# Two residual layers of group normalization and convolution on feature maps

A Trainium2 kernel in raw Bass, and a series of changes to it. Each change is traced through the code, then its result is given.

The kernel takes 16 units of two channel groups, one group in each half of the 128 partitions, through layer X (a per-channel 5x5 kernel merged from `w1`, `w3`, `w5` and `alpha`) and layer Y (a shared 3x3 kernel with a bias), with Y two units behind X. The DVE gathers statistics and adds convolution results back into `xt`, a ring of six units; the scalar engine normalizes into the fp16 tensors `gn_hi`, and Pool, helped by the DVE, makes the remainders `gn_lo`. The PE multiplies banded weights with both parts into `ps`, and `edge` adds the rows that cross a half, which SP carries through DRAM scratch into `halo`. SP and the scalar queue load `x` and store `out`. Counting semaphores alone order the engines and the DMAs.

## The inputs

The reference program's inputs, by name, type and shape:

~~~text
x: float32 [4, 96, 128, 128]
L0_conv_w1: float32 [96, 1, 1, 1]
L0_conv_w3: float32 [96, 1, 3, 3]
L0_conv_w5: float32 [96, 1, 5, 5]
L0_conv_alpha: float32 [4]
L1_conv_w: float32 [1, 1, 3, 3]
L1_conv_b: float32 [1]
~~~

## The kernel

This version passes the check below.

~~~python
import concourse.bass as bass
from concourse import mybir
from contextlib import ExitStack
def preact_conv_stack(nc: bass.Bass, x: bass.AP, w1: bass.AP, w3: bass.AP, w5: bass.AP, alpha: bass.AP,
                      w_b: bass.AP, b_b: bass.AP, out: bass.AP):
    fp32 = mybir.dt.float32
    fp16 = mybir.dt.float16
    bf16 = mybir.dt.bfloat16
    i32 = mybir.dt.int32
    ALU = mybir.AluOpType
    ACT = mybir.ActivationFunctionType
    AX = mybir.AxisListType
    NB, C, H, W = x.shape
    GROUPS = 32
    CG = C // GROUPS
    NU = GROUPS // 2
    P = H
    R = H // 2
    K5 = 5
    PAD = K5 // 2
    WP = W + 2 * PAD
    NM = 2 * K5
    TOEP = 2 * R - 1
    NK = C + 1
    GN_EPS = 1e-5
    SUB = CG * W
    ROW = NB * CG * WP
    EDGE = ROW - 2 * PAD
    HX, HY, HBIAS = 60, 18, 32
    HROWS = (HX, HBIAS + 3)
    FAR = (2, 1)
    TAPS = (range(K5), range(1, K5 - 1))
    NX = 6
    NF = 4
    G_SCALE = 256.0
    W_SCALE = 2.0 ** 14
    ONE = 2.0 ** 15
    X, Y = 0, 1
    LO, HI = slice(0, R), slice(R, P)
    HALVES = (LO, HI)
    ctx = ExitStack()
    with ctx:
        def sb(name, shape, dt=fp32):
            return ctx.enter_context(nc.sbuf_tensor(name, shape, dt))
        def sem(name):
            return ctx.enter_context(nc.semaphore(name))
        diag_dram = nc.dram_tensor("diag_scratch", [NK, TOEP * NM], fp16, kind="Internal").ap()
        edge_dram = [nc.dram_tensor(f"edge_scratch{s}", [2, 2, 2, 2, FAR[s], ROW], fp16, kind="Internal").ap() for s in (X, Y)]
        tap_dram = [nc.dram_tensor(f"tap_scratch{s}", [2, 2, 2, 2 * FAR[s] * len(TAPS[s]), ROW], fp16, kind="Internal").ap()
                    for s in (X, Y)]
        k_w1 = sb("k_w1", [NK, 1])
        k_w3 = sb("k_w3", [NK, 3, 3])
        k_w5 = sb("k_w5", [NK, K5, K5])
        k_alpha = sb("k_alpha", [NK, 4])
        k_b = sb("k_b", [NK, 1])
        kern = sb("kern", [NK, K5, K5])
        k_mid = sb("k_mid", [NK, 1])
        k_max = sb("k_max", [NK, 1])
        k_min = sb("k_min", [NK, 1])
        k_abs = sb("k_abs", [NK, 1])
        k_pow = sb("k_pow", [NK, 1])
        k_inv = sb("k_inv", [NK, 1])
        k_bias = sb("k_bias", [NK, 3])
        k_rest2 = sb("k_rest2", [NK, 2])
        k_unscale = sb("k_unscale", [NK, R], bf16)
        diag = sb("diag", [NK, TOEP, NM], fp16)
        ident = sb("ident", [NK, NK], fp16)
        identb = sb("identb", [NK, NK], bf16)
        pick_x = sb("pick_x", [NK, 4, R], fp16)
        pick_y = sb("pick_y", [NK, 3, R], fp16)
        unscale = sb("unscale", [P, NU * CG + 1])
        ones_mean = sb("ones_mean", [P, R])
        ones_var = sb("ones_var", [P, R])
        eps_t = sb("eps_t", [P, 1])
        warm = sb("warm", [P, 1])
        halo_w = [sb("halo_wX", [P, NU * CG, 2, R], fp16), sb("halo_wY", [P, 2, R], fp16)]
        band3_raw = sb("band3_raw", [P, R * NM], fp16)
        band3 = sb("band3", [P, R * NM], fp16)
        band_raw = sb("band_raw", [P, 2, CG, R * NM], fp16)
        band5 = sb("band5", [P, 2, CG, R * NM], fp16)
        xt = sb("xt", [P, NX, NB, CG, 2, W])
        gn_f = [sb(f"gn_f{s}", [P, NF, CG, 2, W]) for s in "XY"]
        gn = [sb(f"gn{s}", [P, 2, 2, 2, NB, CG, WP], fp16) for s in "XY"]
        gn_hi = [t[:, :, 0, :, :, :, :] for t in gn]
        gn_lo = [t[:, :, 1, :, :, :, :] for t in gn]
        halo = [sb(f"halo{s}", [P, 2, NB, CG, WP], fp16) for s in "XY"]
        stats = sb("stats", [P, 2, NB, 2, 6])
        var = sb("var", [P, 2 * NB])
        var_eps = sb("var_eps", [P, 2 * NB])
        std = sb("std", [P, 2 * NB])
        newton = sb("newton", [P, 2 * NB])
        g_mul = sb("g_mul", [P, 2, 2 * NB])
        g_add = sb("g_add", [P, 2, 2 * NB])
        ps = ctx.enter_context(nc.psum_tensor("ps", [P, CG, 2, 4 * W], fp32))
        ps_s = ctx.enter_context(nc.psum_tensor("ps_s", [P, 4 * W], fp32))
        ps_t = ctx.enter_context(nc.psum_tensor("ps_t", [P, 4 * W], fp32))
        mean = ps_t[:, 0:2 * NB]
        dev = ps_t[:, 32:32 + 8 * NB]
        r0 = ps_t[:, 96:96 + 2 * NB]
        k_in = sem("k_in")
        k_rest = sem("k_rest")
        diag_zero = sem("diag_zero")
        ident_ready = sem("ident_ready")
        picks_zero = sem("picks_zero")
        halo_w_zero = sem("halo_w_zero")
        halo_ones = sem("halo_ones")
        k_step = sem("k_step")
        picks_ready = sem("picks_ready")
        halo_w_made = sem("halo_w_made")
        halo_w_ready = sem("halo_w_ready")
        k_first_out = sem("k_first_out")
        k_out = sem("k_out")
        const_ready = sem("const_ready")
        pads_zero = sem("pads_zero")
        flipped = sem("flipped")
        band3_in = sem("band3_in")
        flip3_done = sem("flip3_done")
        x_first_in = [sem(f"x_first_in{b}") for b in range(NB)]
        x_in = [sem(f"x_in{r}") for r in range(NX)]
        band_in = [sem(f"band_in{p}") for p in range(2)]
        stored = [sem(f"stored{r}") for r in range(NX)]
        edges_landed = [sem(f"edges_landed{s}") for s in "XY"]
        edges_spread_out = [sem(f"edges_spread_out{s}") for s in "XY"]
        halo_in = [[sem(f"halo_in{s}{p}") for p in range(2)] for s in "XY"]
        conv_done = [sem("conv1_done"), sem("conv2_done")]
        evac_done = [sem("evac1_done"), sem("evac2_done")]
        stats_done = sem("stats_done")
        mean_done = sem("mean_done")
        dev_done = sem("dev_done")
        var_done = sem("var_done")
        var_read = sem("var_read")
        std_done = sem("std_done")
        norm_step = sem("norm_step")
        affine_ready = sem("affine_ready")
        hi_done = [sem(f"hi_done{s}") for s in "XY"]
        f_done = [sem(f"f_done{s}") for s in "XY"]
        lo_split_done = [sem(f"lo_split_done{s}") for s in "XY"]
        lo_done = [sem(f"lo_done{s}") for s in "XY"]
        NORM_OPS = 9
        WARM_UP = 11
        LAST = NU - 1
        LAG = 2
        PERIODS = NU + LAG
        block = ctx.enter_context(nc.Block())
        def x_landed(n):
            return 128 * (n // NX + 1) - (128 if n % NX == 0 else 0)
        def halo_landed(n):
            return 64 * (n // 2 + 1)
        def split(s, i):
            return (s, i) in ((X, 0), (Y, LAST))
        def edges_out(eng, s, i):
            p = i % 2
            pitch = gn[s][0:1, 0, 0, 0, 0, 0, :].ap[0][0]
            eng.wait_ge(lo_done[s], NB * (i + 1))
            if split(s, i):
                eng.wait_ge(lo_split_done[s], 2)
            eng.wait_ge(hi_done[s], NB * (i + 1))
            for side in range(2):
                if s == X:
                    for g in range(2):
                        row = R * g + (0, R - 2)[side]
                        src = gn[s][row:row + 2, p, :, 1 - side, :, :, :].rearrange("r h b c w -> r h (b c w)")
                        eng.dma_start(edge_dram[s][p, g, :, side, :, :].rearrange("h r e -> r h e"), src).then_inc(edges_landed[s], 16)
                else:
                    row = (0, R - 1)[side]
                    src = gn[s][row:row + 1, p, :, 1 - side, :, :, :]
                    eng.dma_start(edge_dram[s][p, :, :, side, 0, :],
                                  bass.AP(src.tensor, src.offset, [[R * pitch, 2], [2 * ROW, 2], [1, ROW]]))\
                       .then_inc(edges_landed[s], 16)
        def edges_spread(eng, s, i):
            p = i % 2
            taps = TAPS[s]
            eng.wait_ge(edges_landed[s], (64, 32)[s] * (i + 1))
            src = edge_dram[s][p, 0, 0, 0, 0:1, :]
            dst = tap_dram[s][p, 0, 0, 0:1, :]
            rows = 8 * FAR[s]
            eng.dma_start(bass.AP(dst.tensor, dst.offset, [[len(taps) * ROW, rows], [ROW, len(taps)], [1, EDGE]]),
                          bass.AP(src.tensor, src.offset + taps[0], [[ROW, rows], [1, len(taps)], [1, EDGE]]))\
               .then_inc(edges_spread_out[s], 16)
        def edges_in(eng, s, i):
            p = i % 2
            n = 2 * FAR[s] * len(TAPS[s])
            eng.wait_ge(edges_spread_out[s], 16 * (i + 1))
            if i >= 2:
                eng.wait_ge(conv_done[s], 4 * CG * (i - 1))
            for g in range(2):
                eng.dma_start(halo[s][R * g:R * g + 2 * n, p, :, :, :].rearrange("r b c w -> r (b c w)")[:, 0:EDGE],
                              tap_dram[s][p, g, :, :, 0:EDGE].rearrange("h r e -> (h r) e")).then_inc(halo_in[s][p], 16)
                eng.dma_start(halo[s][R * g + 2 * n:R * g + 3 * n, p, :, :, :].rearrange("r b c w -> r (b c w)")[:, 0:EDGE],
                              tap_dram[s][p, g, 0, :, 0:EDGE]).then_inc(halo_in[s][p], 16)
        def load_x(eng, n, b, done):
            for g in range(2):
                c = 2 * CG * n + CG * g
                eng.dma_start(xt[HALVES[g], n % NX, b, :, :, :].rearrange("p c e w -> p (c e) w"),
                              x[b, c:c + CG, :, :].rearrange("c (e p) w -> p (c e) w", e=2)).then_inc(done, 16)
        def store(eng, n, b):
            for g in range(2):
                c = 2 * CG * n + CG * g
                eng.dma_start(out[b, c:c + CG, :, :].rearrange("c (e p) w -> p (c e) w", e=2),
                              xt[HALVES[g], n % NX, b, :, :, :].rearrange("p c e w -> p (c e) w"))\
                   .then_inc(stored[n % NX], 16)
        @block.sync
        def _(sp):
            with nc.allow_non_contiguous_dma(reason="a few small weights"):
                sp.dma_start(k_w1[0:C, :], w1.rearrange("c a h w -> c (a h w)")).then_inc(k_in, 16)
                sp.dma_start(k_w5[0:C, :, :], w5.rearrange("c a h w -> c (a h) w")).then_inc(k_in, 16)
                sp.dma_start(k_w3[C:NK, :, :], w_b.rearrange("c a h w -> c (a h) w")).then_inc(k_in, 16)
                sp.dma_start(k_b[C:NK, :], b_b.rearrange("(a n) -> a n", a=1)).then_inc(k_in, 16)
            for b in range(2, NB):
                load_x(sp, 0, b, x_first_in[b])
            def load_band(k):
                for g in range(2):
                    rows = diag_dram[2 * CG * k + CG * g:2 * CG * k + CG * g + 1, :]
                    sp.dma_start(band_raw[HALVES[g], k % 2, :, :],
                                 bass.AP(rows.tensor, rows.offset, [[NM, R], [TOEP * NM, CG], [1, R * NM]]))\
                      .then_inc(band_in[k % 2], 16)
            sp.wait_ge(k_step, 14)
            sp.dma_start(diag_dram[0:2 * CG, :], diag[0:2 * CG, :, :].rearrange("k d m -> k (d m)")).then_inc(k_first_out, 16)
            sp.dma_start(diag_dram[2 * CG:NK, :], diag[2 * CG:NK, :, :].rearrange("k d m -> k (d m)")).then_inc(k_out, 16)
            sp.wait_ge(k_first_out, 16)
            load_band(0)
            sp.wait_ge(k_out, 16)
            shared = diag_dram[C:NK, :]
            for rows in HALVES:
                sp.dma_start(band3_raw[rows, :], bass.AP(shared.tensor, shared.offset, [[NM, R], [1, R * NM]]))\
                  .then_inc(band3_in, 16)
            load_band(1)
            for b in range(NB):
                load_x(sp, 2, b, x_in[2])
            edges_out(sp, X, 0)
            edges_spread(sp, X, 0)
            edges_in(sp, X, 0)
            sp.wait_ge(halo_ones, 1)
            def store_part(n, batches):
                if n >= 0:
                    sp.wait_ge(evac_done[Y], CG * (n + 1))
                    for b in batches:
                        store(sp, n, b)
            def load_part(n, batches):
                if 3 <= n < NU:
                    if n >= NX:
                        sp.wait_ge(stored[n % NX], 128 * (n // NX))
                    for b in batches:
                        load_x(sp, n, b, x_in[n % NX])
            for j in range(PERIODS):
                y = j - LAG
                if y >= 0:
                    edges_out(sp, Y, y)
                if j < NU:
                    store_part(j - 3, (0, 1))
                if y >= 0:
                    edges_spread(sp, Y, y)
                if j < NU:
                    store_part(j - 3, (2, 3))
                if y >= 0:
                    edges_in(sp, Y, y)
                if j >= NU:
                    store_part(j - 3, range(NB))
                if j + 2 < NU:
                    sp.wait_ge(flipped, j + 1)
                    load_band(j + 2)
                load_part(j + 3, (0, 1))
                if j + 1 < NU:
                    edges_out(sp, X, j + 1)
                load_part(j + 3, (2,))
                if j + 1 < NU:
                    edges_spread(sp, X, j + 1)
                load_part(j + 3, (3,))
                if j + 1 < NU:
                    edges_in(sp, X, j + 1)
            store_part(LAST, (0, 1))
            for r in range(NX):
                sp.wait_ge(stored[r], 128 * ((LAST - r) // NX + 1))
        @block.tensor
        def _(pe):
            def tiles(s, c, weights, moving, first, last):
                for half in range(2):
                    for rows in HALVES:
                        to = rows if half == 0 else (HI if rows == LO else LO)
                        mm = nc.tensor.matmul(ps[to, c, half, :], weights(rows, half), moving(rows, half),
                                              start=first, stop=last)
                        if last:
                            mm.then_inc(conv_done[s], 1)
            def conv(s, i, c):
                p = i % 2
                taps = TAPS[s]
                parts = [(t, m, gn_hi[s]) for t in taps for m in (t, K5 + t)] + [(t, t, gn_lo[s]) for t in taps]
                if c == 0:
                    pe.wait_ge(hi_done[s], NB * (i + 1))
                    if s == X:
                        pe.wait_ge(flipped, i + 1)
                    elif i == 0:
                        pe.wait_ge(flip3_done, 1)
                if s == X and i >= 3:
                    pe.wait_ge(evac_done[Y], CG * (i - 3) + c + 1)
                elif s == X and i >= 1:
                    pe.wait_ge(evac_done[X], CG * (i - 1) + c + 1)
                elif s == Y:
                    pe.wait_ge(evac_done[X], CG * min(i + LAG, LAST) + c + 1)
                    if i + LAG > LAST:
                        pe.wait_ge(evac_done[Y], CG * (i - 1) + c + 1)
                for n, (t, m, src) in enumerate(parts):
                    if c == 0 and src is gn_lo[s] and t == taps[0]:
                        pe.wait_ge(lo_done[s], NB * (i + 1))
                        if split(s, i):
                            pe.wait_ge(lo_split_done[s], 2)
                    def band(rows, half):
                        return band5[rows, p, c, m::NM] if s == X else band3[rows, m::NM]
                    tiles(s, c, band, lambda rows, half: src[rows, p, half, :, c, t:t + W], n == 0, False)
            def edge(s, i, c):
                if c == 0:
                    pe.wait_ge(halo_in[s][i % 2], halo_landed(i))
                def used(rows):
                    return slice(rows.start, rows.start + HROWS[s])
                tiles(s, c, lambda rows, half: halo_w[s][used(rows), CG * i + c, half, :] if s == X else halo_w[s][used(rows), half, :],
                      lambda rows, half: halo[s][used(rows), i % 2, :, c, 0:W], False, True)
            def mean_product(n):
                if n > 0:
                    pe.wait_ge(var_read, n)
                pe.wait_ge(stats_done, n + 1)
                for rows in HALVES:
                    nc.tensor.matmul(ps_s[rows, 0:8 * NB], ones_mean[rows, :],
                                     stats[rows, :, :, :, :].rearrange("h s b e (d t) -> h (s b e d) t", d=2)[:, :, 1],
                                     start=True, stop=True).then_inc(mean_done, 1)
            def var_product(n):
                pe.wait_ge(dev_done, n + 1)
                for rows in HALVES:
                    nc.tensor.matmul(ps_s[rows, 0:24 * NB], ones_var[rows, :],
                                     stats[rows, :, :, :, :].rearrange("h s b e t -> h (s b e t)"),
                                     start=True, stop=True).then_inc(var_done, 1)
            def halo_weights():
                pe.wait_ge(ident_ready, 3)
                pe.wait_ge(picks_ready, 9)
                for g, rows in enumerate(HALVES):
                    def of_half(t):
                        return t[:, 0:C].rearrange("k (a g c) -> k a g c", g=2, c=CG)[:, :, g, :]
                    for q in range(4):
                        nc.tensor.matmul(ps[rows, 2, 1, 64 * q:64 * q + NU * CG], pick_x[:, q, :], of_half(ident),
                                         start=True, stop=True)
                    for q in range(3):
                        nc.tensor.matmul(ps[rows, 2, 1, 256 + 4 * q:257 + 4 * q], pick_y[:, q, :], ident[:, C:NK],
                                         start=True, stop=True)
                    nc.tensor.matmul(ps[rows, 2, 1, 320:320 + NU * CG], k_unscale[:, :], of_half(identb),
                                     start=True, stop=True)
                    nc.tensor.matmul(ps[rows, 2, 1, 320 + NU * CG:321 + NU * CG], k_unscale[:, :], identb[:, C:NK],
                                     start=True, stop=True).then_inc(halo_w_made, 1)
            pe.wait_ge(const_ready, 3)
            for _ in range(WARM_UP):
                nc.tensor.matmul(ps[LO, 2, 0, 0:R], ones_mean[LO, :], ones_mean[LO, :], start=True, stop=True)
            mean_product(0)
            var_product(0)
            pe.wait_ge(pads_zero, 8)
            def whole(s, i, c):
                conv(s, i, c)
                edge(s, i, c)
            for i in range(PERIODS):
                if i == 0:
                    conv(X, i, 0)
                    halo_weights()
                    conv(X, i, 1)
                    mean_product(1)
                    pe.wait_ge(halo_w_ready, 9)
                    conv(X, i, 2)
                    var_product(1)
                    for c in range(CG):
                        edge(X, i, c)
                elif i < NU:
                    for c in range(CG):
                        whole(X, i, c)
                if i < LAG:
                    mean_product(i + 2)
                    var_product(i + 2)
                else:
                    conv(Y, i - LAG, 0)
                    conv(Y, i - LAG, 1)
                    edge(Y, i - LAG, 0)
                    if i < NU:
                        mean_product(i + 2)
                    conv(Y, i - LAG, 2)
                    edge(Y, i - LAG, 1)
                    if i < NU:
                        var_product(i + 2)
                    edge(Y, i - LAG, 2)
        @block.scalar
        def _(act):
            with nc.allow_non_contiguous_dma(reason="a few small weights"):
                act.dma_start(k_w3[0:C, :, :], w3.rearrange("c a h w -> c (a h) w")).then_inc(k_in, 16)
                act.dma_start(k_alpha[0:C, :], alpha.rearrange("(a n) -> a n", a=1).to_broadcast([C, 4])).then_inc(k_in, 16)
            for b in range(2):
                load_x(act, 0, b, x_first_in[b])
            for b in range(NB):
                load_x(act, 1, b, x_in[1])
            act.wait_ge(const_ready, 3)
            nc.scalar.activation(warm[:, :], eps_t[:, :], ACT.Sqrt)
            def root(n):
                act.wait_ge(norm_step, NORM_OPS * n + 4)
                nc.scalar.activation(std[:, :], var[:, :], ACT.Sqrt, bias=eps_t[:, 0:1]).then_inc(std_done, 1)
            def normalize(s, i, n, at, both=True):
                act.wait_ge(affine_ready, n + 1)
                if i == 0:
                    act.wait_ge(pads_zero, 8)
                if i >= 2:
                    act.wait_ge(conv_done[s], 4 * CG * (i - 1))
                for b in range(NB):
                    k = NB * i + b
                    by = dict(bias=g_add[:, n % 2, at + b:at + b + 1], scale=g_mul[:, n % 2, at + b:at + b + 1])
                    src = xt[:, i % NX, b, :, :, :]
                    if both:
                        if k >= NF:
                            act.wait_ge(lo_done[s], k - NF + 1)
                        if s == X and i == 1 and b == 0:
                            act.wait_ge(lo_split_done[X], 2)
                        nc.scalar.activation(gn_f[s][:, k % NF, :, :, :], src, ACT.Identity, **by)
                    nc.scalar.activation(gn_hi[s][:, i % 2, :, b, :, PAD:PAD + W].rearrange("p e c w -> p c e w"), src,
                                         ACT.Identity, **by).then_inc(hi_done[s], 1)
            def halo_weights():
                act.wait_ge(halo_w_made, 2)
                act.wait_ge(halo_w_zero, 1)
                nc.scalar.copy(unscale[:, :], ps[:, 2, 1, 320:321 + NU * CG]).then_inc(halo_w_ready, 1)
                made = ps[:, 2, 1, 0:256].rearrange("p (q n) -> p n q", q=4)
                for q in range(4):
                    nc.scalar.copy(halo_w[X][:, :, (1, 1, 0, 0)[q], (0, 1, R - 2, R - 1)[q]], made[:, 0:NU * CG, q])\
                      .then_inc(halo_w_ready, 1)
                for q, half, at in ((0, 1, slice(0, 1)), (2, 1, slice(1, R)), (1, 0, slice(R - 1, R)), (2, 0, slice(0, R - 1))):
                    nc.scalar.copy(halo_w[Y][:, half, at], ps[:, 2, 1, 256 + 4 * q:257 + 4 * q].to_broadcast([P, at.stop - at.start]))\
                      .then_inc(halo_w_ready, 1)
            root(0)
            normalize(X, 0, 0, 0, False)
            halo_weights()
            root(1)
            normalize(X, 1, 1, 0)
            for j in range(1, NU + 1):
                root(j + 1)
                if j + 1 < NU:
                    normalize(X, j + 1, j + 1, 0)
                normalize(Y, j - 1, j + 1, NB, j < NU)
            act.wait_ge(evac_done[Y], CG * NU)
            for b in (2, 3):
                store(act, LAST, b)
        @block.vector
        def _(dve):
            for t in (k_w1[C:NK, :], k_w5[C:NK, :, :], k_alpha[C:NK, 0:2], k_alpha[C:NK, 3:4], k_b[0:C, :]):
                nc.vector.memset(t, 0.0).then_inc(k_rest, 1)
            nc.vector.memset(k_alpha[C:NK, 2:3], 1.0).then_inc(k_rest, 1)
            nc.vector.memset(ones_mean[:, :], 1.0 / (4 * R)).then_inc(const_ready, 1)
            nc.vector.memset(ones_var[:, :], 1.0 / (4 * R * SUB // 2)).then_inc(const_ready, 1)
            nc.vector.memset(eps_t[:, :], GN_EPS).then_inc(const_ready, 1)
            for s in (X, Y):
                for p in range(2):
                    for at in (0, PAD + W):
                        nc.vector.memset(gn[s][:, p, :, :, :, :, at:at + PAD].rearrange("h k e b c w -> h (k e b c) w"), 0.0)\
                          .then_inc(pads_zero, 1)
            nc.vector.memset(halo_w[X][:, :, :, :], 0.0).then_inc(halo_w_zero, 1)
            nc.vector.memset(stats[:, :, :, :, :], 0.0).then_inc(const_ready, 1)
            nc.vector.memset(pick_x[:, :, :], 0.0).then_inc(picks_zero, 1)
            nc.vector.memset(pick_y[:, :, :], 0.0).then_inc(picks_zero, 1)
            def stats_of(at, i, b):
                if i == 0 and b == 0 and at == X:
                    dve.wait_ge(const_ready, 4)
                flat = xt[:, i % NX, b, :, :, :].rearrange("p c e w -> p (c e w)")
                for e in range(2):
                    st = nc.vector.bn_stats(stats[:, at, b, e, :], flat[:, SUB * e:SUB * (e + 1)])
                return st
            halves = stats[:, :, :, :, :].rearrange("h s b e (d t) -> h (s b) (e d) t", d=2)[:, :, :, 1]
            def deviations(n):
                dve.wait_ge(mean_done, 2 * (n + 1))
                nc.vector.tensor_reduce(mean, ps_s[:, 0:8 * NB].rearrange("h (b e) -> h b e", e=4),
                                        AX.X, ALU.add).then_inc(norm_step, 1)
                dve.wait_ge(norm_step, NORM_OPS * n + 1)
                by_sub = dev.rearrange("h (b e) -> h b e", e=4)
                mean_of = mean.unsqueeze(2).to_broadcast([P, 2 * NB, 4])
                nc.vector.tensor_tensor(by_sub, halves, mean_of, ALU.subtract).then_inc(norm_step, 1)
                dve.wait_ge(norm_step, NORM_OPS * n + 2)
                nc.vector.tensor_tensor(halves, halves, mean_of, ALU.subtract).then_inc(norm_step, 1)
                dve.wait_ge(norm_step, NORM_OPS * n + 3)
                nc.vector.scalar_tensor_tensor(out=halves, in0=by_sub, scalar=float(SUB // 2), in1=halves,
                                               op0=ALU.mult, op1=ALU.mult).then_inc(dev_done, 1)
            def affine(n):
                dve.wait_ge(var_done, 2 * (n + 1))
                sums = ps_s[:, 0:24 * NB].rearrange("h (b e t) -> h b e t", e=4, t=3)[:, :, :, 1:3]
                nc.vector.tensor_reduce(var[:, :], sums, AX.XY, ALU.add).then_inc(norm_step, 1)
                dve.wait_ge(norm_step, NORM_OPS * n + 4)
                nc.vector.tensor_scalar(var_eps[:, :], var[:, :], GN_EPS, None, ALU.add).then_inc(var_read, 1)
                dve.wait_ge(std_done, n + 1)
                nc.vector.reciprocal(r0, std[:, :]).then_inc(norm_step, 1)
                dve.wait_ge(norm_step, NORM_OPS * n + 5)
                dve.wait_ge(var_read, n + 1)
                nc.vector.tensor_tensor(newton[:, :], r0, var_eps[:, :], ALU.mult).then_inc(norm_step, 1)
                dve.wait_ge(norm_step, NORM_OPS * n + 6)
                nc.vector.tensor_tensor(newton[:, :], r0, newton[:, :], ALU.mult).then_inc(norm_step, 1)
                dve.wait_ge(norm_step, NORM_OPS * n + 7)
                nc.vector.tensor_scalar(newton[:, :], newton[:, :], -0.5 * G_SCALE, 1.5 * G_SCALE, ALU.mult, ALU.add)\
                  .then_inc(norm_step, 1)
                dve.wait_ge(norm_step, NORM_OPS * n + 8)
                if n >= 2:
                    dve.wait_ge(hi_done[X], NB * min(n - 1, NU))
                if n >= 4:
                    dve.wait_ge(hi_done[Y], NB * (n - 3))
                nc.vector.tensor_tensor(g_mul[:, n % 2, :], r0, newton[:, :], ALU.mult).then_inc(norm_step, 1)
                dve.wait_ge(norm_step, NORM_OPS * n + 9)
                nc.vector.scalar_tensor_tensor(out=g_add[:, n % 2, :], in0=mean, scalar=-1.0, in1=g_mul[:, n % 2, :],
                                               op0=ALU.mult, op1=ALU.mult).then_inc(affine_ready, 1)
            def in_order(dst, src, n):
                return nc.vector.tensor_copy(dst.bitcast(i32).rearrange("h (c o m) -> h c o m", c=n, m=NM // 2),
                                             src.bitcast(i32).rearrange("h (c o m) -> h c o m", c=n, m=NM // 2)[:, :, ::-1, :])
            def flip(k):
                dve.wait_ge(band_in[k % 2], 32 * (k // 2 + 1))
                if k > 1:
                    dve.wait_ge(conv_done[X], 4 * CG * (k - 1))
                in_order(band5[:, k % 2, :, :].rearrange("h c o -> h (c o)"),
                         band_raw[:, k % 2, :, :].rearrange("h c o -> h (c o)"), CG).then_inc(flipped, 1)
            def evacuate(s, i, c):
                dve.wait_ge(conv_done[s], 4 * CG * i + 4 * (c + 1))
                at = CG * i + c if s == X else NU * CG
                r = i % NX
                for rows, half in ((slice(0, P), 0), (LO, 1), (HI, 1)):
                    frm = rows if half == 0 else (HI if rows == LO else LO)
                    here = xt[rows, r, :, c, half, :]
                    ev = nc.vector.scalar_tensor_tensor(
                        out=here, in0=ps[frm, c, half, :].rearrange("h (b w) -> h b w", b=NB),
                        scalar=unscale[rows, at:at + 1], in1=here, op0=ALU.mult, op1=ALU.add)
                ev.then_inc(evac_done[s], 1)
            def whole_part(s, i, n, at):
                dve.wait_ge(affine_ready, n + 1)
                for b in range(NB):
                    k = NB * i + b
                    if k >= NF:
                        dve.wait_ge(lo_done[s], k - NF + 1)
                    nc.vector.tensor_scalar(gn_f[s][:, k % NF, :, :, :], xt[:, i % NX, b, :, :, :],
                                            g_mul[:, n % 2, at + b:at + b + 1], g_add[:, n % 2, at + b:at + b + 1],
                                            ALU.mult, ALU.add).then_inc(f_done[s], 1)
            def low_split(s, i):
                for b in (1, 3):
                    dve.wait_ge(hi_done[s], NB * i + b + 1)
                    dve.wait_ge(f_done[s], b + 1)
                    nc.vector.tensor_tensor(gn_lo[s][:, i % 2, :, b, :, PAD:PAD + W].rearrange("p e c w -> p c e w"),
                                            gn_f[s][:, (NB * i + b) % NF, :, :, :],
                                            gn_hi[s][:, i % 2, :, b, :, PAD:PAD + W].rearrange("p e c w -> p c e w"),
                                            ALU.subtract).then_inc(lo_split_done[s], 1)
            def x_stats(i, b):
                if i == 0:
                    dve.wait_ge(x_first_in[b], 32)
                elif b == 0:
                    dve.wait_ge(x_in[i % NX], x_landed(i))
                return stats_of(X, i, b)
            def y_stats(i):
                dve.wait_ge(evac_done[X], CG * (i + 1))
                for b in range(NB):
                    st = stats_of(Y, i, b)
                st.then_inc(stats_done, 1)
            dve.wait_ge(k_in, 96)
            dve.wait_ge(k_rest, 6)
            nc.vector.tensor_scalar(kern[:, :, :], k_w5[:, :, :], k_alpha[:, 3:4], None, ALU.mult).then_inc(k_step, 1)
            nc.vector.scalar_tensor_tensor(out=k_mid[:, :], in0=k_w1[:, :], scalar=k_alpha[:, 1:2], in1=k_alpha[:, 0:1],
                                           op0=ALU.mult, op1=ALU.add).then_inc(k_step, 1)
            nc.vector.scalar_tensor_tensor(out=k_abs[:, :], in0=k_b[:, :], scalar=-1.0, in1=k_b[:, :],
                                           op0=ALU.mult, op1=ALU.max).then_inc(k_step, 1)
            dve.wait_ge(k_step, 3)
            nc.vector.scalar_tensor_tensor(out=kern[:, 1:4, 1:4], in0=k_w3[:, :, :], scalar=k_alpha[:, 2:3],
                                           in1=kern[:, 1:4, 1:4], op0=ALU.mult, op1=ALU.add).then_inc(k_step, 1)
            dve.wait_ge(k_step, 4)
            nc.vector.tensor_tensor(kern[:, 2, 2:3], kern[:, 2, 2:3], k_mid[:, :], ALU.add).then_inc(k_step, 1)
            dve.wait_ge(k_step, 5)
            nc.vector.tensor_reduce(k_max[:, :], kern[:, :, :], AX.XY, ALU.max)
            nc.vector.tensor_reduce(k_min[:, :], kern[:, :, :], AX.XY, ALU.min).then_inc(k_step, 1)
            dve.wait_ge(k_step, 6)
            nc.vector.scalar_tensor_tensor(out=k_pow[:, :], in0=k_min[:, :], scalar=-1.0, in1=k_max[:, :],
                                           op0=ALU.mult, op1=ALU.max).then_inc(k_step, 1)
            dve.wait_ge(k_step, 7)
            nc.vector.scalar_tensor_tensor(out=k_pow[:, :], in0=k_abs[:, :], scalar=2.0 ** -7, in1=k_pow[:, :],
                                           op0=ALU.mult, op1=ALU.max).then_inc(k_step, 1)
            dve.wait_ge(k_step, 8)
            nc.vector.tensor_scalar(k_pow[:, :], k_pow[:, :], 2.0 ** -100, None, ALU.max).then_inc(k_step, 1)
            dve.wait_ge(k_step, 9)
            nc.vector.tensor_scalar(k_pow[:, :].bitcast(i32), k_pow[:, :].bitcast(i32), 0x7F800000, None,
                                    ALU.bitwise_and).then_inc(k_step, 1)
            dve.wait_ge(k_step, 10)
            nc.vector.reciprocal(k_inv[:, :], k_pow[:, :]).then_inc(k_step, 1)
            dve.wait_ge(k_step, 11)
            nc.vector.tensor_scalar(kern[:, :, :], kern[:, :, :], k_inv[:, 0:1], W_SCALE, ALU.mult, ALU.mult)\
              .then_inc(k_step, 1)
            x_stats(0, 0)
            dve.wait_ge(k_step, 12)
            dve.wait_ge(diag_zero, 1)
            mid = diag[:, R - 1 - PAD:R + PAD, :]
            nc.vector.tensor_copy(mid[:, :, 0:K5], kern[:, :, :]).then_inc(k_step, 1)
            x_stats(0, 1)
            dve.wait_ge(k_step, 13)
            nc.vector.tensor_tensor(mid[:, :, K5:NM], kern[:, :, :], mid[:, :, 0:K5], ALU.subtract).then_inc(k_step, 1)
            x_stats(0, 2)
            x_stats(0, 3).then_inc(stats_done, 1)
            deviations(0)
            flip(0)
            affine(0)
            whole_part(X, 0, 0, 0)
            low_split(X, 0)
            dve.wait_ge(picks_zero, 2)
            dve.wait_ge(k_step, 14)
            pick_rows = pick_x[:, :, 0:HX].rearrange("k q (u s j t) -> k q u s j t", u=3, s=2, t=K5)
            for q, side, js, rows in ((0, 1, 2, 0), (1, 1, 1, 0), (2, 0, 1, 4), (3, 0, 2, 3)):
                for u in range(3):
                    m = K5 if u == 2 else 0
                    j = slice(1, 2) if q == 1 else slice(0, js)
                    pk = nc.vector.tensor_copy(pick_rows[:, q, u, side, j, :],
                                               mid[:, rows:rows + js, m:m + K5])
                pk.then_inc(picks_ready, 1)
            for q, side, row in ((0, 1, 1), (1, 0, 3)):
                for u in range(3):
                    m = K5 if u == 2 else 0
                    at = 6 * u + 3 * side
                    pk = nc.vector.tensor_copy(pick_y[:, q, at:at + 3], mid[:, row, m + 1:m + 4])
                pk.then_inc(picks_ready, 1)
            nc.vector.tensor_scalar(k_rest2[:, 0:1], k_b[:, :], k_inv[:, 0:1], 2.0 ** 7, ALU.mult, ALU.mult).then_inc(k_step, 1)
            dve.wait_ge(k_step, 15)
            nc.vector.tensor_copy(pick_y[:, 2, HBIAS:HBIAS + 1], k_rest2[:, 0:1]).then_inc(k_step, 1)
            dve.wait_ge(k_step, 16)
            nc.vector.tensor_tensor(k_rest2[:, 1:2], k_rest2[:, 0:1], pick_y[:, 2, HBIAS:HBIAS + 1], ALU.subtract)\
              .then_inc(k_step, 1)
            dve.wait_ge(k_step, 17)
            nc.vector.tensor_copy(pick_y[:, 2, HBIAS + 1:HBIAS + 2], k_rest2[:, 1:2]).then_inc(k_step, 1)
            dve.wait_ge(k_step, 18)
            nc.vector.tensor_tensor(pick_y[:, 2, HBIAS + 2:HBIAS + 3], k_rest2[:, 1:2],
                                    pick_y[:, 2, HBIAS + 1:HBIAS + 2], ALU.subtract).then_inc(k_step, 1)
            dve.wait_ge(k_step, 19)
            for q in range(2):
                nc.vector.tensor_copy(pick_y[:, q, HBIAS:HBIAS + 3], pick_y[:, 2, HBIAS:HBIAS + 3]).then_inc(picks_ready, 1)
            nc.vector.tensor_scalar(k_unscale[:, :], k_pow[:, 0:1].to_broadcast([NK, R]), 1.0 / (W_SCALE * G_SCALE), None,
                                    ALU.mult).then_inc(picks_ready, 1)
            dve.wait_ge(band3_in, 32)
            in_order(band3[:, :], band3_raw[:, :], 1).then_inc(flip3_done, 1)
            for b in range(NB):
                st = x_stats(1, b)
            st.then_inc(stats_done, 1)
            deviations(1)
            affine(1)
            for i in range(PERIODS):
                if 1 <= i <= NU:
                    affine(i + 1)
                if i == NU:
                    whole_part(Y, LAST, NU + 1, NB)
                    low_split(Y, LAST)
                if i + 1 < NU:
                    flip(i + 1)
                if i + 2 < NU:
                    x_stats(i + 2, 0)
                    x_stats(i + 2, 1)
                if i < NU:
                    if i == 0:
                        dve.wait_ge(halo_w_ready, 1)
                    evacuate(X, i, 0)
                if i + 2 < NU:
                    x_stats(i + 2, 2)
                    x_stats(i + 2, 3)
                if i < NU:
                    evacuate(X, i, 1)
                    evacuate(X, i, 2)
                    y_stats(i)
                if i >= LAG:
                    evacuate(Y, i - LAG, 0)
                    if i < NU:
                        deviations(i + 2)
                    evacuate(Y, i - LAG, 1)
                    evacuate(Y, i - LAG, 2)
                elif i < NU:
                    deviations(i + 2)
        @block.gpsimd
        def _(pool):
            nc.gpsimd.memset(diag[:, :, :], 0.0).then_inc(diag_zero, 1)
            nc.gpsimd.memset(halo[Y][:, :, :, :, :], ONE).then_inc(halo_ones, 1)
            nc.gpsimd.memset(ident[:, :], 0.0).then_inc(ident_ready, 1)
            pool.wait_ge(ident_ready, 1)
            nc.gpsimd.affine_select(out=ident[:, :], in_=ident[:, :], pattern=[[-1, NK]], compare_op=ALU.not_equal,
                                    fill=1.0, base=0, channel_multiplier=1).then_inc(ident_ready, 1)
            pool.wait_ge(ident_ready, 2)
            nc.gpsimd.tensor_copy(identb[:, :], ident[:, :]).then_inc(ident_ready, 1)
            def low_split(s, i):
                pool.wait_ge(pads_zero, 8)
                for b in (0, 2):
                    pool.wait_ge(hi_done[s], NB * i + b + 1)
                    pool.wait_ge(f_done[s], b + 1)
                    nc.gpsimd.tensor_tensor(gn_lo[s][:, i % 2, :, b, :, PAD:PAD + W].rearrange("p e c w -> p c e w"),
                                            gn_f[s][:, (NB * i + b) % NF, :, :, :],
                                            gn_hi[s][:, i % 2, :, b, :, PAD:PAD + W].rearrange("p e c w -> p c e w"),
                                            ALU.subtract).then_inc(lo_done[s], 2)
            def low_part(s, i):
                if i >= 2:
                    pool.wait_ge(conv_done[s], 4 * CG * (i - 1))
                for b in range(NB):
                    k = NB * i + b
                    pool.wait_ge(hi_done[s], k + 1)
                    nc.gpsimd.tensor_tensor(gn_lo[s][:, i % 2, :, b, :, PAD:PAD + W].rearrange("p e c w -> p c e w"),
                                            gn_f[s][:, k % NF, :, :, :],
                                            gn_hi[s][:, i % 2, :, b, :, PAD:PAD + W].rearrange("p e c w -> p c e w"),
                                            ALU.subtract).then_inc(lo_done[s], 1)
            low_split(X, 0)
            low_part(X, 1)
            for j in range(1, NU + 1):
                if j + 1 < NU:
                    low_part(X, j + 1)
                if j < NU:
                    low_part(Y, j - 1)
            low_split(Y, LAST)
_INS = ["x", "L0_conv_w1", "L0_conv_w3", "L0_conv_w5", "L0_conv_alpha", "L1_conv_w", "L1_conv_b"]
def kernel(**inputs):
    import numpy as _np
    import concourse.bacc as _bacc
    from concourse import mybir as _mybir
    from concourse.bass_utils import run_bass_kernel_spmd as _run
    nc = _bacc.Bacc("TRN2", target_bir_lowering=False, num_devices=1)
    arrays, args = {}, []
    for name in _INS:
        a = _np.ascontiguousarray(inputs[name])
        arrays[f"in_{name}_dram"] = a
        args.append(nc.dram_tensor(f"in_{name}_dram", a.shape, _mybir.dt.from_np(a.dtype), kind="ExternalInput").ap())
    args.append(nc.dram_tensor("out_0_dram", inputs["x"].shape, _mybir.dt.float32, kind="ExternalOutput").ap())
    preact_conv_stack(nc, *args)
    r = _run(nc, [arrays], core_ids=[0])
    return r.results[0]["out_0_dram"]
~~~

## The check

Each version is built for the chip and then run in the instruction-level simulator with its race detector on. The run must end, and the outputs must be finite and agree with the reference within bounds. A version can fail by a data race (a PSUM bank conflict among them), a semaphore race, a deadlock, NaN or inf, wrong values, a read of memory that it has not written, or a refusal by the build. The simulator fills memory that was never written with NaN and refuses most reads of bytes that still belong to an earlier tile.

## Change 1, to the kernel above

~~~diff
--- before.py
+++ after.py
@@ -103,7 +103,7 @@
         ident_ready = sem("ident_ready")
         picks_zero = sem("picks_zero")
         halo_w_zero = sem("halo_w_zero")
-        halo_ones = sem("halo_ones")
+        halo_zero = sem("halo_zero")
         k_step = sem("k_step")
         picks_ready = sem("picks_ready")
         halo_w_made = sem("halo_w_made")
@@ -230,7 +230,7 @@
             edges_out(sp, X, 0)
             edges_spread(sp, X, 0)
             edges_in(sp, X, 0)
-            sp.wait_ge(halo_ones, 1)
+            sp.wait_ge(halo_zero, 3)
             def store_part(n, batches):
                 if n >= 0:
                     sp.wait_ge(evac_done[Y], CG * (n + 1))
@@ -268,7 +268,7 @@
                 load_part(j + 3, (3,))
                 if j + 1 < NU:
                     edges_in(sp, X, j + 1)
-            store_part(LAST, (0, 1))
+            store_part(LAST, range(NB))
             for r in range(NX):
                 sp.wait_ge(stored[r], 128 * ((LAST - r) // NX + 1))
         @block.tensor
@@ -347,6 +347,7 @@
             pe.wait_ge(const_ready, 3)
             for _ in range(WARM_UP):
                 nc.tensor.matmul(ps[LO, 2, 0, 0:R], ones_mean[LO, :], ones_mean[LO, :], start=True, stop=True)
+            halo_weights()
             mean_product(0)
             var_product(0)
             pe.wait_ge(pads_zero, 8)
@@ -356,12 +357,11 @@
             for i in range(PERIODS):
                 if i == 0:
                     conv(X, i, 0)
-                    halo_weights()
+                    mean_product(1)
                     conv(X, i, 1)
-                    mean_product(1)
+                    var_product(1)
                     pe.wait_ge(halo_w_ready, 9)
                     conv(X, i, 2)
-                    var_product(1)
                     for c in range(CG):
                         edge(X, i, c)
                 elif i < NU:
@@ -434,9 +434,6 @@
                 if j + 1 < NU:
                     normalize(X, j + 1, j + 1, 0)
                 normalize(Y, j - 1, j + 1, NB, j < NU)
-            act.wait_ge(evac_done[Y], CG * NU)
-            for b in (2, 3):
-                store(act, LAST, b)
         @block.vector
         def _(dve):
             for t in (k_w1[C:NK, :], k_w5[C:NK, :, :], k_alpha[C:NK, 0:2], k_alpha[C:NK, 3:4], k_b[0:C, :]):
@@ -451,6 +448,7 @@
                         nc.vector.memset(gn[s][:, p, :, :, :, :, at:at + PAD].rearrange("h k e b c w -> h (k e b c) w"), 0.0)\
                           .then_inc(pads_zero, 1)
             nc.vector.memset(halo_w[X][:, :, :, :], 0.0).then_inc(halo_w_zero, 1)
+            nc.vector.memset(halo[Y][:, :, :, :, :], 0.0).then_inc(halo_zero, 1)
             nc.vector.memset(stats[:, :, :, :, :], 0.0).then_inc(const_ready, 1)
             nc.vector.memset(pick_x[:, :, :], 0.0).then_inc(picks_zero, 1)
             nc.vector.memset(pick_y[:, :, :], 0.0).then_inc(picks_zero, 1)
@@ -590,10 +588,6 @@
             x_stats(0, 2)
             x_stats(0, 3).then_inc(stats_done, 1)
             deviations(0)
-            flip(0)
-            affine(0)
-            whole_part(X, 0, 0, 0)
-            low_split(X, 0)
             dve.wait_ge(picks_zero, 2)
             dve.wait_ge(k_step, 14)
             pick_rows = pick_x[:, :, 0:HX].rearrange("k q (u s j t) -> k q u s j t", u=3, s=2, t=K5)
@@ -626,6 +620,10 @@
                 nc.vector.tensor_copy(pick_y[:, q, HBIAS:HBIAS + 3], pick_y[:, 2, HBIAS:HBIAS + 3]).then_inc(picks_ready, 1)
             nc.vector.tensor_scalar(k_unscale[:, :], k_pow[:, 0:1].to_broadcast([NK, R]), 1.0 / (W_SCALE * G_SCALE), None,
                                     ALU.mult).then_inc(picks_ready, 1)
+            flip(0)
+            affine(0)
+            whole_part(X, 0, 0, 0)
+            low_split(X, 0)
             dve.wait_ge(band3_in, 32)
             in_order(band3[:, :], band3_raw[:, :], 1).then_inc(flip3_done, 1)
             for b in range(NB):
@@ -666,7 +664,6 @@
         @block.gpsimd
         def _(pool):
             nc.gpsimd.memset(diag[:, :, :], 0.0).then_inc(diag_zero, 1)
-            nc.gpsimd.memset(halo[Y][:, :, :, :, :], ONE).then_inc(halo_ones, 1)
             nc.gpsimd.memset(ident[:, :], 0.0).then_inc(ident_ready, 1)
             pool.wait_ge(ident_ready, 1)
             nc.gpsimd.affine_select(out=ident[:, :], in_=ident[:, :], pattern=[[-1, NK]], compare_op=ALU.not_equal,
@@ -693,6 +690,11 @@
                                             gn_hi[s][:, i % 2, :, b, :, PAD:PAD + W].rearrange("p e c w -> p c e w"),
                                             ALU.subtract).then_inc(lo_done[s], 1)
             low_split(X, 0)
+            pool.wait_ge(halo_zero, 1)
+            for rows in HALVES:
+                ones = slice(rows.start + HBIAS, rows.start + HBIAS + 3)
+                nc.gpsimd.memset(halo[Y][ones, :, :, :, :], ONE).then_inc(halo_zero, 1)
+            pool.wait_ge(halo_zero, 3)
             low_part(X, 1)
             for j in range(1, NU + 1):
                 if j + 1 < NU:
~~~

The change moves `halo_weights()` on the PE ahead of `mean_product(0)`, moves DVE work for the first unit behind the picks, splits the fill of `halo[Y]` into zeros and ones, and gives SP all final stores. Two things are to be checked: whether `picks_ready` can reach 9 before `mean_product(0)` is issued, and whether `halo_zero` reaches 3 before any `edges_in` writes `halo[Y]`.

`halo_weights()` opens with `pe.wait_ge(ident_ready, 3)`, met by three Pool steps, and `pe.wait_ge(picks_ready, 9)`. The nine increments are all the DVE's: four from `pick_x`, two from the first `pick_y` loop, two from the bias copies and one from `k_unscale`. They stand behind `deviations(0)`, which begins with `dve.wait_ge(mean_done, 2 * (n + 1))`, here 2. Only the two matmuls of `mean_product(0)` raise `mean_done` to 2, and on the PE they now follow `halo_weights()`. The PE holds at `picks_ready` 0 for the DVE, and the DVE holds at `mean_done` 0 for the PE.

`halo_zero` gets one increment from the DVE fill and two from the Pool fills. `sp.wait_ge(halo_zero, 3)` precedes the loop with every `edges_in(sp, Y, y)`, so that order holds. The Pool fills carry a second fault: no wait covers the `tensor_tensor` of `low_split(X, 0)` before them. It is not met, because `low_split` needs `hi_done[X]`, hence `affine(0)`, which lies behind `deviations(0)`. The circle closes first: a deadlock.

Verdict: it deadlocks.

Result: the version deadlocked.

~~~text
DeadlockException: Deadlock detected!
simulate(): machine quiescent with 45 timeline(s) still parked — deadlock:
  core 0 I-6219: parked on SemWait { wait: SyncWait { sync_type: semaphore, id: 154, ant_name: Some("norm_step"), wait_mode: sem_ge_imm, wait_value: Some(4), wait_reg: None }, receive_overhead_ns: 8 }
  core 0 I-6221: parked on DeviceAcquire { device: Engine { engine: Activation, component: WAIT_STAGE }, role: OTHER, parts: DeviceParts { mask: 65535, mode: 0 } }
  core 0 I-6759: parked on SemWait { wait: SyncWait { sync_type: semaphore, id: 149, ant_name: Some("mean_done"), wait_mode: sem_ge_imm, wait_value: Some(2), wait_reg: None }, receive_overhead_ns: 7 }
  core 0 I-6761: parked on DeviceAcquire { device: Engine { engine: DVE, component: WAIT_STAGE }, role: OTHER, parts: DeviceParts { mask: 65535, mode: 0 } }
[cut]
~~~

## Change 2, to the kernel above

~~~diff
--- before.py
+++ after.py
@@ -355,38 +355,32 @@
                 edge(s, i, c)
             for i in range(PERIODS):
                 if i == 0:
-                    conv(X, i, 0)
-                    halo_weights()
-                    conv(X, i, 1)
-                    mean_product(1)
-                    pe.wait_ge(halo_w_ready, 9)
-                    conv(X, i, 2)
-                    var_product(1)
+                    for c in range(CG):
+                        if c == 2:
+                            pe.wait_ge(halo_w_ready, 9)
+                        conv(X, i, c)
                     for c in range(CG):
                         edge(X, i, c)
                 elif i < NU:
                     for c in range(CG):
                         whole(X, i, c)
                 if i < LAG:
-                    mean_product(i + 2)
-                    var_product(i + 2)
+                    mean_product(i + 1)
+                    var_product(i + 1)
                 else:
-                    conv(Y, i - LAG, 0)
-                    conv(Y, i - LAG, 1)
-                    edge(Y, i - LAG, 0)
+                    whole(Y, i - LAG, 0)
+                    whole(Y, i - LAG, 1)
                     if i < NU:
-                        mean_product(i + 2)
-                    conv(Y, i - LAG, 2)
-                    edge(Y, i - LAG, 1)
+                        mean_product(i + 1)
+                    whole(Y, i - LAG, 2)
                     if i < NU:
-                        var_product(i + 2)
-                    edge(Y, i - LAG, 2)
+                        var_product(i + 1)
         @block.scalar
         def _(act):
             with nc.allow_non_contiguous_dma(reason="a few small weights"):
                 act.dma_start(k_w3[0:C, :, :], w3.rearrange("c a h w -> c (a h) w")).then_inc(k_in, 16)
                 act.dma_start(k_alpha[0:C, :], alpha.rearrange("(a n) -> a n", a=1).to_broadcast([C, 4])).then_inc(k_in, 16)
-            for b in range(2):
+            for b in range(NB):
                 load_x(act, 0, b, x_first_in[b])
             for b in range(NB):
                 load_x(act, 1, b, x_in[1])
~~~

The change rewrites the PE loop without its call of `halo_weights()`, shifts the `mean_product` and `var_product` indices to `i + 1`, and has the scalar queue load all batches of the first unit. Two things are to be checked: whether `halo_w_ready` reaches the 9 that the PE waits for, and whether `x_first_in[b]` at 32 means that batch `b` has landed and is not written again.

The nine increments of `halo_w_ready` come from the scalar engine's `halo_weights()`: one for `unscale`, four for `halo_w[X]`, four for `halo_w[Y]`. They follow `act.wait_ge(halo_w_made, 2)`, and only the PE's `halo_weights()` raises `halo_w_made`. Its call is gone, so both counts stay at 0 and `pe.wait_ge(halo_w_ready, 9)` cannot pass. That wait lies behind `conv(X, i, 1)`, which needs data already loaded and normalized.

SP issues `load_x(sp, 0, b, x_first_in[b])` for batches 2 and 3, and the scalar queue now issues the same loads for batches 0 to 3. Batches 2 and 3 of `xt` slot 0 are each written by four DMAs, so `x_first_in[b]` runs to 64 while `dve.wait_ge(x_first_in[b], 32)` is unchanged; 32 can be two copies of one half.

The Trainium skill's page "DMA: Bandwidth & Descriptors" names the completion semaphore as the ordering a kernel author has between DMAs. Neither queue waits before these loads, so two unordered writes hit the same bytes. They stand near the queue heads, behind a few small weight loads, so this data race precedes the PE's stall.

Verdict: it fails with a data race.

Result: the version failed with a data race.

~~~text
RaceCondition: Single-core race (core 0)
WRITE(xt) without proper synchronization with prior op WRITE(xt) that updates x_first_in2 to 16, but this WRITE only waited on x_first_in2 >= 0. Both are SDMA packets (numbered per (queue, engine) ring, over the whole run, in the order their producers registered them): prior is packets on HWDGE queue of SP (qSPDynamicHW) engines 0,1,2,3,4,5,6,7,8,9,10,11,12,13,14,15 (#4 on engine 0); current is packets on HWDGE queue of Activation (qActDynamicHW) engines 0,1,2,3,4,5,6,7,8,9,10,11,12,13,14,15 (#6 on engine 0): different DMA queues, and nothing but a waited semaphore orders packets across queues [cut]
[cut]
~~~

## Change 3, to the kernel above

~~~diff
--- before.py
+++ after.py
@@ -259,16 +259,23 @@
                 if j + 2 < NU:
                     sp.wait_ge(flipped, j + 1)
                     load_band(j + 2)
-                load_part(j + 3, (0, 1))
+                if 2 <= j:
+                    edges_spread(sp, Y, j - 2)
+                if j + 3 < NU:
+                    if j >= 3:
+                        sp.wait_ge(stored[(j - 3) % NX], 128 * ((j - 3) // NX + 1))
+                    for b in range(NB):
+                        load_x(sp, j + 3, b, x_in[(j + 3) % NX])
+                if 2 <= j:
+                    edges_in(sp, Y, j - 2)
                 if j + 1 < NU:
                     edges_out(sp, X, j + 1)
-                load_part(j + 3, (2,))
-                if j + 1 < NU:
                     edges_spread(sp, X, j + 1)
-                load_part(j + 3, (3,))
-                if j + 1 < NU:
                     edges_in(sp, X, j + 1)
-            store_part(LAST, (0, 1))
+            for n in range(PERIODS - 3, NU):
+                sp.wait_ge(evac_done[Y], CG * (n + 1))
+                for b in range(NB):
+                    store(sp, n, b)
             for r in range(NX):
                 sp.wait_ge(stored[r], 128 * ((LAST - r) // NX + 1))
         @block.tensor
@@ -302,8 +309,6 @@
                 for n, (t, m, src) in enumerate(parts):
                     if c == 0 and src is gn_lo[s] and t == taps[0]:
                         pe.wait_ge(lo_done[s], NB * (i + 1))
-                        if split(s, i):
-                            pe.wait_ge(lo_split_done[s], 2)
                     def band(rows, half):
                         return band5[rows, p, c, m::NM] if s == X else band3[rows, m::NM]
                     tiles(s, c, band, lambda rows, half: src[rows, p, half, :, c, t:t + W], n == 0, False)
@@ -347,6 +352,7 @@
             pe.wait_ge(const_ready, 3)
             for _ in range(WARM_UP):
                 nc.tensor.matmul(ps[LO, 2, 0, 0:R], ones_mean[LO, :], ones_mean[LO, :], start=True, stop=True)
+            halo_weights()
             mean_product(0)
             var_product(0)
             pe.wait_ge(pads_zero, 8)
~~~

The change adds `edges_spread` and `edges_in` calls for `Y` on SP, regroups its loads and last stores, drops a PE wait on `lo_split_done`, and adds a `halo_weights()` call before `mean_product(0)`. Two things are to be checked: whether each `halo_in` count the PE awaits stands for the unit it reads, and whether `picks_ready` can reach 9 before `mean_product(0)` is issued.

One `edges_in` call for Y issues four DMAs of 16, so 64, and `halo_landed(n)` is `64 * (n // 2 + 1)`. Iteration `j` already calls `edges_in(sp, Y, y)` with `y = j - LAG`, which is `j - 2`; the new `edges_in(sp, Y, j - 2)` makes it 128 per unit. For unit 2 the PE awaits 128 on `halo_in[Y][0]`, which unit 0 alone supplies, so the count no longer stands for its unit. The dropped `lo_split_done` wait is a further fault: in a split unit `lo_done` counts only Pool's batches 0 and 2.

The added `halo_weights()` waits for `picks_ready` 9 before `mean_product(0)`. All nine increments follow `deviations(0)` on the DVE, which waits for `mean_done` 2. Only the two matmuls of `mean_product(0)` give that, and they stand behind the PE's wait. PE waits for DVE and DVE for PE.

Without `affine(0)` neither `hi_done[X]` nor `lo_done[X]` moves, so SP stays in `edges_out(sp, X, 0)`, ahead of its loop. The other faults are never reached; the kernel deadlocks.

Verdict: it deadlocks.

Result: the version deadlocked.

~~~text
DeadlockException: Deadlock detected!
simulate(): machine quiescent with 49 timeline(s) still parked — deadlock:
  core 0 I-6343: parked on SemWait { wait: SyncWait { sync_type: semaphore, id: 154, ant_name: Some("norm_step"), wait_mode: sem_ge_imm, wait_value: Some(4), wait_reg: None }, receive_overhead_ns: 8 }
  core 0 I-6345: parked on DeviceAcquire { device: Engine { engine: Activation, component: WAIT_STAGE }, role: OTHER, parts: DeviceParts { mask: 65535, mode: 0 } }
  core 0 I-6887: parked on SemWait { wait: SyncWait { sync_type: semaphore, id: 149, ant_name: Some("mean_done"), wait_mode: sem_ge_imm, wait_value: Some(2), wait_reg: None }, receive_overhead_ns: 7 }
  core 0 I-6889: parked on DeviceAcquire { device: Engine { engine: DVE, component: WAIT_STAGE }, role: OTHER, parts: DeviceParts { mask: 65535, mode: 0 } }
[cut]
~~~

## Change 4, to the kernel above

~~~diff
--- before.py
+++ after.py
@@ -268,7 +268,7 @@
                 load_part(j + 3, (3,))
                 if j + 1 < NU:
                     edges_in(sp, X, j + 1)
-            store_part(LAST, (0, 1))
+            store_part(LAST, range(NB))
             for r in range(NX):
                 sp.wait_ge(stored[r], 128 * ((LAST - r) // NX + 1))
         @block.tensor
@@ -434,9 +434,6 @@
                 if j + 1 < NU:
                     normalize(X, j + 1, j + 1, 0)
                 normalize(Y, j - 1, j + 1, NB, j < NU)
-            act.wait_ge(evac_done[Y], CG * NU)
-            for b in (2, 3):
-                store(act, LAST, b)
         @block.vector
         def _(dve):
             for t in (k_w1[C:NK, :], k_w5[C:NK, :, :], k_alpha[C:NK, 0:2], k_alpha[C:NK, 3:4], k_b[0:C, :]):
~~~

The change moves the last unit's stores of batches 2 and 3 from the scalar queue to SP, which now stores all `NB` batches. Two things are to be checked: whether the `evac_done[Y]` wait in `store_part` covers every `xt` batch that SP stores, and whether `stored[LAST % NX]` reaches exactly the count of the final wait once all those stores have landed.

`evacuate` adds into `xt[rows, r, :, c, half, :]`, whose third index spans all four batches, and increments `evac_done[Y]` on the last of its three operations. Sixteen units of three channels give 48, and `store_part(LAST, range(NB))` waits for `CG * (n + 1)`, also 48, before any `store`. The 48th increment is made by the last of these operations and so covers the DVE's earlier ones too, for batches 2 and 3 as well as 0 and 1.

One `store` issues two DMAs of 16, so a unit of four batches gives 128. `LAST % NX` is 3, the slot of units 3, 9 and 15. The loop stores units 3 and 9 at `j` 6 and 12, for 256, and the last call's eight DMAs bring it to 384. The closing wait for `r` 3 is 128 * ((15 - 3) // 6 + 1), also 384. The scalar queue's two calls are gone, so each batch is stored once and the count is exact.

Verdict: it passes the check.

Result: the version passed the check.

## Change 5, on top of change 4

~~~diff
--- before.py
+++ after.py
@@ -268,7 +268,7 @@
                 load_part(j + 3, (3,))
                 if j + 1 < NU:
                     edges_in(sp, X, j + 1)
-            store_part(LAST, range(NB))
+            store_part(LAST, (0, 1))
             for r in range(NX):
                 sp.wait_ge(stored[r], 128 * ((LAST - r) // NX + 1))
         @block.tensor
~~~

The change narrows SP's final `store_part` call for unit `LAST` from `range(NB)` to batches 0 and 1. Two things are to be checked: whether every batch of unit `LAST` is written to `out` by some queue, and whether the increments of `stored[LAST % NX]` add up to the count that SP's closing wait requires.

In the version it starts from, the scalar block ends with its `normalize` calls, and `store` is called only from SP's `store_part`. Units 0 to 12 are stored in the loop with `(0, 1)` and `(2, 3)`, and units 13 and 14 with `range(NB)` at `j` 16 and 17. Unit 15 now has the single call `store_part(LAST, (0, 1))`. No queue writes its batches 2 and 3 to `out`. That is a fault of values, which a comparison could show only once the run had ended.

Each `store` adds 32 to `stored[n % NX]`. Slot 3 serves units 3, 9 and 15, which give 128 + 128 + 64 = 320. The closing loop waits for `128 * ((LAST - r) // NX + 1)`. For `r` 0, 1 and 2 three full units each give the 384 required, and SP passes. For `r` 3 it also requires 384, and 64 are missing.

Every DMA that adds to `stored[3]` stands earlier on SP, and no other engine increments it. The count rests at 320, SP waits for good, and the run cannot end: a deadlock.

Verdict: it deadlocks.

Result: the version deadlocked.

~~~text
DeadlockException: Deadlock detected!
simulate(): machine quiescent with 5 timeline(s) still parked — deadlock:
  Core 0: SP is stuck at I-828 (EventSemaphore, just after kernel.py:199): stored3 (Sem133) is 320 and must be >= 384. Everything found on this core that adds to it has run; SP I-822 (DMACopy, kernel.py:199) is the last in program order.
  Core 0: DVE is stuck at I-8306 (EventSemaphore, just after kernel.py:516): barrier_Pool_Activation_PE_DVE_SP_release (Sem97) is 0 and must be >= 1. PL I-8311 (EventSemaphore) would add 4, but comes 1 instruction after I-8310, where PL is stuck.
  Core 0: ACT is stuck at I-8302 (EventSemaphore, just after kernel.py:414): barrier_Pool_Activation_PE_DVE_SP_release (Sem97) is 0 and must be >= 1. PL I-8311 (EventSemaphore) would add 4, but comes 1 instruction after I-8310, where PL is stuck.
[cut]
~~~
